# A change to a kernel

A Trainium2 kernel in raw Bass. Each change is traced through the code before it is run; then its result is given, and at the end why.

## The inputs

The reference program's inputs, by name, type and shape:

~~~text
x: float32 [32, 32, 256]
ctx_1024: float32 [32, 257, 256]
mask_BxSxS_ik0: int32 [32, 32, 32]
mask_BxS2_if0: int32 [32, 257]
L0_xattn_Wq1: float32 [256, 512]
L0_xattn_Wk1: float32 [256, 512]
L0_xattn_Wv1: float32 [256, 512]
L0_xattn_Wk2: float32 [256, 512]
L0_xattn_Wv2: float32 [256, 512]
L0_xattn_Wo: float32 [512, 256]
L0_xattn_bo: float32 [256]
L0_attn_Wq: float32 [256, 256]
L0_attn_bq: float32 [256]
L0_attn_Wk: float32 [256, 256]
L0_attn_bk: float32 [256]
L0_attn_Wv: float32 [256, 256]
L0_attn_bv: float32 [256]
L0_attn_Wg: float32 [256, 256]
L0_attn_bg: float32 [256]
L0_attn_gamma: float32 [16]
L0_ffn_gate_w: float32 [8, 256]
L0_ffn_gate_b: float32 [8]
L0_ffn_w1: float32 [8, 256, 1024]
L0_ffn_b1: float32 [8, 1024]
L0_ffn_w2: float32 [8, 1024, 256]
L0_ffn_b2: float32 [8, 256]
L0_ffn_sw1: float32 [256, 1024]
L0_ffn_sb1: float32 [1024]
L0_ffn_sw2: float32 [1024, 256]
L0_ffn_sb2: float32 [256]
L1_xattn_sa_w: float32 [6, 4, 256, 256]
L1_xattn_sa_b: float32 [6, 4, 256]
L1_xattn_ca_w: float32 [6, 4, 256, 256]
L1_xattn_ca_b: float32 [6, 4, 256]
L1_xattn_ln_g: float32 [6, 3, 256]
L1_xattn_ln_b: float32 [6, 3, 256]
L1_xattn_w1: float32 [6, 256, 1024]
L1_xattn_b1: float32 [6, 1024]
L1_xattn_w2: float32 [6, 1024, 256]
L1_xattn_b2: float32 [6, 256]
L1_attn_Wqkv: float32 [256, 768]
L1_attn_Wo: float32 [256, 256]
L1_attn_bo: float32 [256]
L1_ffn_g1: float32 [256]
L1_ffn_be1: float32 [256]
L1_ffn_mix_w: float32 [256, 256]
L1_ffn_mix_b: float32 [256]
L1_ffn_g2: float32 [256]
L1_ffn_be2: float32 [256]
L1_ffn_router_w: float32 [256, 8]
L1_ffn_w1: float32 [8, 256, 1024]
L1_ffn_b1: float32 [8, 1024]
L1_ffn_w2: float32 [8, 1024, 256]
L1_ffn_b2: float32 [8, 256]
L2_xattn_Wk: float32 [256, 256]
L2_xattn_bk: float32 [256]
L2_xattn_Wv: float32 [256, 256]
L2_xattn_bv: float32 [256]
L2_xattn_Wq: float32 [256, 256]
L2_xattn_bq: float32 [256]
L2_xattn_Woff: float32 [80, 256]
L2_xattn_boff: float32 [80]
L2_xattn_Wo: float32 [256, 256]
L2_xattn_bo: float32 [256]
L2_attn_proj_mat: float32 [16, 128]
L2_attn_Wq: float32 [256, 256]
L2_attn_bq: float32 [256]
L2_attn_Wk: float32 [256, 256]
L2_attn_bk: float32 [256]
L2_attn_Wv: float32 [256, 256]
L2_attn_bv: float32 [256]
L2_attn_Wo: float32 [256, 256]
L2_attn_bo: float32 [256]
L2_ffn_w_gate: int32 [768, 256]
L2_ffn_w_up: int32 [768, 256]
L2_ffn_w_down: int32 [256, 768]
L3_xattn_Wq: float32 [256, 256]
L3_xattn_bq: float32 [256]
L3_xattn_Wkv: float32 [512, 256]
L3_xattn_bkv: float32 [512]
L3_xattn_q_gamma: float32 [16]
L3_xattn_q_beta: float32 [16]
L3_xattn_k_gamma: float32 [16]
L3_xattn_k_beta: float32 [16]
L3_xattn_Wproj: float32 [256, 256]
L3_xattn_bproj: float32 [256]
L3_attn_a_logit: float32 [256]
L3_attn_W_dx: float32 [272, 256]
L3_attn_b_dx: float32 [256]
L3_attn_W_x: float32 [272, 256]
L3_attn_b_x: float32 [256]
L3_attn_W_gx: float32 [256, 256]
L3_attn_b_gx: float32 [256]
L3_attn_W_ga: float32 [256, 256]
L3_attn_b_ga: float32 [256]
L3_attn_W_o: float32 [256, 256]
L3_attn_b_o: float32 [256]
L3_ffn_Wq: float32 [256, 256]
L3_ffn_bq: float32 [256]
L3_ffn_Wk: float32 [256, 256]
L3_ffn_bk: float32 [256]
L3_ffn_Wv: float32 [256, 256]
L3_ffn_bv: float32 [256]
L3_ffn_Wp: float32 [256, 256]
L3_ffn_bp: float32 [256]
L3_ffn_Wr: float32 [15, 256]
L3_ffn_br: float32 [15]
L3_ffn_Ws: float32 [2, 256]
L3_ffn_bs: float32 [2]
L3_ffn_temperature: float32 [16, 1, 1]
L3_ffn_query_embedding: float32 [16, 1, 16]
~~~

## The kernel

This version passes the check below. Parts that the changes do not touch are left out, as marked.

~~~python
from contextlib import ExitStack
import numpy as np
import concourse.bass as bass
from concourse import mybir
F32 = mybir.dt.float32
I32 = mybir.dt.int32
ALU = mybir.AluOpType
ACT = mybir.ActivationFunctionType
AX = mybir.AxisListType
P = 128
NB = 32
LQ = 32
LK = 257
D = 256
DC = D // P
GB = P // LQ
NG = NB // GB
# ... lines 18 to 120 left out
    def link(ins, behind=0):
        count[0] += 1
        ins.then_inc(sem, 1)
        if count[0] > behind:
            eng.wait_ge(sem, count[0] - behind)
# ... lines 126 to 133 left out
def power(E, pool, s, n, out, x, add, exponent="minus_half"):
    pool.wait_ge(s["var_ready"], n + 1)
    E.nc.gpsimd.tensor_scalar(out, x, add, None, ALU.add).then_inc(s["added_eps"], 1)
    pool.wait_ge(s["added_eps"], n + 1)
    e = E.c(exponent)[:, 0:out.free_size()]
    if len(out.shape) == 3:
        e = e.unsqueeze(2)
    E.nc.gpsimd.tensor_tensor(out, out, e, ALU.pow).then_inc(s["power_ready"], 1)
# ... lines 142 to 145 left out
    E.nc.all_engine_barrier(sem_only=True)
def send_for(E, name, pairs):
    if name not in E.loads:
        E.loads[name] = (E.st.enter_context(E.nc.semaphore(f"{name}_weights")), len(pairs))
# ... lines 150 to 164 left out
def joint_attention(E, tag, wq, wkT, wv, wo, own_w, rows, ctx_rows, value_weights, send_later):
# ... lines 166 to 176 left out
    for it in range(T + 3):
# ... lines 178 to 188 left out
    with ExitStack() as st:
        s, handles = signals(st, nc, tag, "n_ready job_done evac_dve evac_act scores_done max_ready exp_done transposed copied_dve copied_act "
                             "pv_done heads_ready turned attn_copied x_done ctx0 ctx1 rows0 rows1 rows2 zeroed dve_step var_ready added_eps power_ready")
        def sb(name, shape):
            return st.enter_context(nc.sbuf_tensor(f"{tag}_{name}", shape, F32))
        n_sb, stats, nT, ytmp = sb("n", [P, D]), sb("stats", [P, 9]), sb("nT", [P, DC, P]), sb("ytmp", [P, D])
# ... lines 195 to 201 left out
        def wait_evacuated(eng, n):
            eng.wait_ge(s["evac_" + jobs[n][2]], evacuated[n])
        def live(K):
            return REST + dh * (K % 2), dh * (1 - K % 2)
        with nc.Block(no_gpsimd_drain=True) as block:
# ... lines 207 to 223 left out
            def _(pe):
# ... lines 225 to 230 left out
                def job(kind, arg):
# ... lines 232 to 277 left out
                def scores(K):
                    g, j = K // GB, K % GB
                    for t in range(2):
                        wait_evacuated(pe, number["QK", (g, 1, t)])
                    wait_evacuated(pe, number["k1", g])
                    await_context(g)
                    if K:
                        pe.wait_ge(s["exp_done"], 2 * K)
                    for i in range(M):
                        for t in range(2):
                            half = slice(dh * t, dh * (t + 1))
                            mm(ps[LQ * i:LQ * (i + 1), SCORE + t, 0:LQ], qT[half, g % 2, i, LQ * j:LQ * (j + 1)], KT[half, g % 2, j, i], start=True, stop=True)
                    for t in range(2):
                        for c in range(DC):
                            last = mm(ps[:, SCORE + t, LQ:KS], QK[:, g % 2, c, t, j], E.ctx[:, g % 2, c, j * LK:(j + 1) * LK], start=c == 0, stop=c == DC - 1)
                    last.then_inc(s["scores_done"], 1)
# ... lines 294 to 346 left out
            def _(dve):
# ... lines 348 to 353 left out
                def take(kind, arg):
                    n = number[kind, arg]
                    dve.wait_ge(s["job_done"], n + 1)
                    o = bank(n)
                    if kind == "q":
                        last = v.tensor_scalar(qT[:, arg % 2].rearrange("p m t -> p (m t)"), o, 0.125, None, ALU.mult)
                    elif kind == "QK":
                        g, c, t = arg
                        last = v.tensor_copy(QK[:, g % 2, c, t].rearrange("p j (i q) -> p j i q", i=M), o.rearrange("p (i j q) -> p j i q", i=M, j=GB))
                    elif kind == "PC":
                        last = v.tensor_copy(PC[:, arg % 2].rearrange("p c t x -> p (c t x)"), o)
                    elif kind == "rest":
                        if arg < 3:
                            dve.wait_ge(s["zeroed"], 3)
                        else:
                            dve.wait_ge(s["pv_done"], 2 * (arg - 3) + 2)
                        v.tensor_copy(rest[0:REST, arg % 3], o[0:REST])
                        last = v.tensor_copy(rest[dh:dh + REST, arg % 3], o[dh:dh + REST])
                    elif kind == "y":
                        dve.wait_ge(value_weights[0], 16 * value_weights[1])
                        v.tensor_tensor(ytmp[:], o[:, 0:D], rows["bo"], ALU.add).then_inc(s["evac_dve"], 1)
                        dve.wait_ge(s["evac_dve"], evacuated[n])
                        v.tensor_tensor(E.x[:, arg], ytmp[:], E.x[:, arg], ALU.add).then_inc(s["x_done"], 1)
                        dve.wait_ge(s["x_done"], arg + 1)
                        return
                    last.then_inc(s["evac_dve"], 1)
# ... lines 380 to 426 left out
            def _(act):
                a = nc.scalar.activation
                def take(kind, arg):
                    n = number[kind, arg]
                    act.wait_ge(s["job_done"], n + 1)
                    o = bank(n)
                    if kind == "n":
                        if arg:
                            act.wait_ge(s["job_done"], number["rest", 2 * arg - 1] + 1)
                        last = nc.scalar.copy(nT[:].rearrange("p c t -> p (c t)"), o[:, 0:D])
                    elif kind == "k1":
                        if arg >= 2:
                            act.wait_ge(s["scores_done"], GB * (arg - 1))
                        last = nc.scalar.copy(KT[:, arg % 2], o.rearrange("p (m j q) -> p j m q", m=M, j=GB))
                    elif kind == "QK":
                        g, c, t = arg
                        last = nc.scalar.copy(QK[:, g % 2, c, t].rearrange("p j (i q) -> p j i q", i=M), o.rearrange("p (i j q) -> p j i q", i=M, j=GB))
                    last.then_inc(s["evac_act"], 1)
# ... lines 445 to 454 left out
                def copy_transposed(K):
                    act.wait_ge(s["transposed"], K + 1)
                    if K >= 2:
                        act.wait_ge(s["pv_done"], K - 1)
                    nc.scalar.copy(pT[:, K % 2, 0].rearrange("p c t -> p (c t)"), ps[:, TURN, 0:3 * P]).then_inc(s["copied_act"], 1)
                def copy_turned(K):
                    g, j = K // GB, K % GB
                    act.wait_ge(s["turned"], K + 1)
# ... lines 463 to 477 left out
def context_attention(E, tag, wq, wk, wv, wo, rows, bq, bk, norm, last_v):
    nc, ps = E.nc, E.ps
    U = DC * GB
    KC = 2
    KW = KC * P
# ... lines 483 to 490 left out
    for it in its:
# ... lines 492 to 497 left out
        for job in placed:
# ... lines 499 to 502 left out
    for job in jobs:
        seen[job[3]] += 1
        evacuated.append(("evac_" + job[3], seen[job[3]]))
    with ExitStack() as st:
# ... lines 507 to 509 left out
        def sb(name, shape):
            return st.enter_context(nc.sbuf_tensor(f"{tag}_{name}", shape, F32))
        n_sb, stats, nT, qT = sb("n", [P, D]), sb("stats", [P, 9]), sb("nT", [P, DC, P]), sb("qT", [P, DC, P])
        qblk = sb("qblk", [P, 2, DC, GB, 2 * LQ])
        KT, V = sb("KT", [P, 2, DC, GB * KW]), sb("V", [P, 2, GB, KC, D])
# ... lines 515 to 520 left out
        sq, rstd = sb("sq", [P, 2, DC, 2 * KW]), sb("rstd", [P, DC, 2 * KW])
        last_k, last_r, less_last = sb("last_k", [P, DC, NB]), sb("last_r", [P, DC, NB]), sb("less_last", [P, DC, NB])
        def need_evacuated(eng, tile, kind, arg=None):
            name, n = evacuated[at[tile, kind, arg]]
            eng.wait_ge(s[name], n)
        def need_job(eng, tile, kind, arg=None):
            eng.wait_ge(s["job_done"], at[tile, kind, arg] + 1)
        def need(eng, name, n):
            if n > 0:
                eng.wait_ge(s[name], n)
        with nc.Block(no_gpsimd_drain=True) as blk:
# ... lines 532 to 535 left out
                        need_job(sp, tile - 2, "V", GB - 1)
# ... lines 537 to 540 left out
            def _(pe):
                mm, tr = nc.tensor.matmul, nc.tensor.transpose
                def job(n, tile, kind, arg, e):
# ... lines 544 to 588 left out
                def scores(K):
                    tile, cc, j = K // U, K % U // GB, K % GB
                    if K % U == 0:
                        need_evacuated(pe, tile, "qvar")
                        pe.wait_ge(s["keys_ready"], (tile + 1) * 2)
                    need(pe, "exp_done", 2 * K)
                    for a in range(2):
                        for r in (0, 2, 1, 3):
                            rows, half = slice(32 * r, 32 * (r + 1)), slice(64 * (r % 2), 64 * (r % 2 + 1))
                            last = mm(ps[half, r // 2, a * KW:(a + 1) * KW], qblk[rows, tile % 2, cc, j + a], KT[rows, tile % 2, cc, (j + a) * KW:(j + a + 1) * KW], start=True, stop=True)
                    last.then_inc(s["scores_done"], 1)
# ... lines 600 to 607 left out
                def values(K):
# ... lines 609 to 615 left out
                        need_evacuated(pe, tile, "V", GB - 1)
# ... lines 617 to 619 left out
                    last.then_inc(s["pv_done"], 1)
# ... lines 621 to 641 left out
            def _(dve):
# ... lines 643 to 652 left out
                def take(n, tile, kind, arg, e):
# ... lines 654 to 675 left out
                            need(dve, "pv_done", (tile - 1) * U)
# ... lines 677 to 716 left out
                def own_heads(half):
                    tile, cc = half // DC, half % DC
                    dve.wait_ge(s["pv_done"], (half + 1) * GB)
# ... lines 720 to 724 left out
                    own, last_share = blend[:, 0], blend[:, 1]
# ... lines 726 to 730 left out
                    v.tensor_tensor(at, own, last_share, ALU.add).then_inc(s["heads_ready"], 1)
# ... lines 732 to 752 left out
            def _(act):
                a = nc.scalar.activation
                def take(n, tile, kind, arg, e):
# ... lines 756 to 763 left out
                    if kind == "kvar":
# ... lines 765 to 767 left out
                        a(rstd[:, m], o, ACT.Ln, scale=1.0 / 16, bias=E.c("eps5")).then_inc(s["evac_act"], 1)
                        if m == DC - 1:
                            need_evacuated(act, tile, "kvar", arg)
                            a(rstd[:], rstd[:], ACT.Exp, scale=-0.5).then_inc(s["rstd_ready"], 1)
# ... lines 772 to 809 left out
                for it in its:
                    early = 0
                    if 0 <= it - 2 < UNITS:
                        K = it - 2
                        act.wait_ge(s["transposed"], K + 1)
                        need(act, "pv_done", K - 3)
                        nc.scalar.copy(pT[:, K % 4].rearrange("p t c x -> p (t c x)"), ps[:, TURN]).then_inc(s["copied"], 1)
                    if 0 <= it < UNITS and it % 2 == 0:
                        for b in by_unit[it][0:1]:
                            take(*b)
                        early = 1
                        exponentials(it)
                    for b in by_unit[it][early:]:
                        take(*b)
# ... lines 824 to 826 left out
def self_attention(E, tag, w, bq=None, bk=None, rope=None, unit_norm=False, query_scale=None, decay=None, bv_row=None, gate_row=None,
                   bv_cols=None, bo=None, heads_gate=None):
    nc, ps = E.nc, E.ps
    SC, VAL, RING, RB = 0, 2, 6, 2
    wq, wk, wv, wo = w
    gated = gate_row is not None
    norms = unit_norm or query_scale is not None
# ... lines 834 to 840 stand in the diff
    number = {j: i for i, j in enumerate(jobs)}
    evacuated = []
    seen = {"dve": 0, "act": 0}
    for kind, _ in jobs:
        seen[engine_of[kind]] += 1
# ... lines 846 to 856 stand in the diff
        attn, attnT = sb("attn", [2, D]), sb("attnT", [2, DC, P])
        gate = sb("gate", [3, D]) if gated else None
        if heads_gate is not None:
            y_all, share, best = sb("y_all", [NG, D + 17]), sb("share", [6, GB]), sb("best", [GB, 8])
# ... lines 861 to 863 left out
        def wait_evacuated(eng, kind, tile):
            name, n = evacuated[number[kind, tile]]
            eng.wait_ge(s[name], n)
# ... lines 867 to 873 stand in the diff
            @block.tensor
            def _(pe):
                mm, tr = nc.tensor.matmul, nc.tensor.transpose
                def job(kind, g):
# ... lines 878 to 885 left out
                    elif kind == "qk":
# ... lines 887 to 894 left out
                    elif kind == "gate":
                        for c in range(DC):
                            last = mm(o[:, 0:D], nT[:, g % 2, c], wo[:, c], start=c == 0, stop=c == DC - 1)
                    elif kind == "rot":
                        wait_evacuated(pe, "qk", g)
                        last = mm(o, E.c(rope), qk[:, g % 2].rearrange("p a b -> p (a b)"), start=True, stop=True)
# ... lines 901 to 904 left out
                def scores(g):
                    pe.wait_ge(s["qblk_ready"], g + 1)
                    if g:
                        pe.wait_ge(s["shifted" if decay is None else "pT_ready"], g)
                    for c in range(DC):
                        for j in range(GB):
                            for r in (0, 2, 1, 3):
                                rows = slice(32 * r, 32 * (r + 1))
                                last = mm(ps[64 * (r % 2):64 * (r % 2 + 1), SC + r // 2, (GB * c + j) * LQ:(GB * c + j + 1) * LQ], qblk[rows, g % 2, c, j],
                                          qk[rows, g % 2, 2 + c, LQ * j:LQ * (j + 1)], start=True, stop=True)
                    last.then_inc(s["scores_done"], 1)
                def values(g):
                    pe.wait_ge(s["pT_ready"], g + 1)
                    wait_spread(pe, g)
                    if g:
                        pe.wait_ge(s["attn_ready" if gated else "y_taken"], g)
                    for c in range(DC):
                        for t in range(2):
                            for turn in range(4):
                                for b in range(4):
                                    j, h = (b + turn) % 4, 8 * c + 4 * t + b
                                    rows, at = slice(LQ * b, LQ * (b + 1)), (8 * t + GB * c + j) * LQ
                                    last = mm(ps[LQ * j:LQ * (j + 1), VAL + b, (2 * c + t) * 16:(2 * c + t + 1) * 16], pT[rows, g % 2, at:at + LQ],
                                              V[rows, g % 3, j, 16 * h:16 * (h + 1)], start=True, stop=True)
                    last.then_inc(s["pv_done"], 1)
                def turned(g):
                    pe.wait_ge(s["attn_ready"], g + 1)
                    for c in range(DC):
                        last = tr(ps[:, VAL, P + c * P:P + (c + 1) * P], attn[:, g % 2, c * P:(c + 1) * P], E.c("ident"))
                    last.then_inc(s["turned"], 1)
                def output(g):
                    pe.wait_ge(s["attnT_ready"], g + 1)
                    for c in range(DC):
                        last = mm(ps[:, VAL + 1, P:P + D], attnT[:, g % 2, c], wo[:, c], start=c == 0, stop=c == DC - 1)
                    if heads_gate is not None:
                        for c in range(DC):
                            last = mm(ps[:, VAL + 1, P + D:P + D + 17], attnT[:, g % 2, c], E.small("Wrs")[:, c], start=c == 0, stop=c == DC - 1)
                    last.then_inc(s["y_ready"], 1)
                job("n", 0)
# ... lines 944 to 965 stand in the diff
            def _(dve):
                v = nc.vector
                link = chain(dve, s["dve_step"])
                def statistics(g):
                    link(v.bn_stats(stats[:, g, 0:6], E.x[:, g]))
                    v.bn_aggr(stats[:, g, 6:8], stats[:, g, 0:6]).then_inc(s["var_ready"], 1)
                def normalise(g):
                    dve.wait_ge(s["power_ready"], g + 1)
# ... lines 974 to 976 left out
                def shift(g):
                    dve.wait_ge(s["scores_done"], g + 1)
                    both = ps[:, SC:SC + 2, 0:8 * LQ].rearrange("p t (a k) -> p t a k", k=LQ)
                    if decay is not None:
                        for t in range(2):
                            last = v.tensor_tensor(probs[:, g % 2, t].rearrange("p (c j) k -> p c j k", c=DC), both[:, t].rearrange("p (c j) k -> p c j k", c=DC),
                                                   decay[:, t].unsqueeze(2).to_broadcast([P, DC, GB, LQ]), ALU.mult)
                        link(last)
                        if g >= 2:
                            dve.wait_ge(s["pv_done"], g - 1)
                        v.transpose(pT[:, g % 2], probs[:, g % 2].rearrange("p t a k -> p (t a k)")).then_inc(s["pT_ready"], 1)
                        return
                    link(v.tensor_reduce(top[:], both, AX.X, ALU.max))
                    v.tensor_tensor(probs[:, g % 2], both, top[:].unsqueeze(3).to_broadcast([P, 2, 8, LQ]), ALU.subtract).then_inc(s["shifted"], 1)
                def divide(g):
# ... lines 992 to 995 left out
                    if g >= 2:
                        dve.wait_ge(s["pv_done"], g - 1)
                    v.transpose(pT[:, g % 2], probs[:, g % 2].rearrange("p t a k -> p (t a k)")).then_inc(s["pT_ready"], 1)
# ... lines 999 to 1013 stand in the diff
                        wait_evacuated(dve, "qk", g)
                    v.tensor_tensor(tmp[:, 0:norm_cols], q2, q2, ALU.mult).then_inc(s["squared"], 1)
# ... lines 1016 to 1021 stand in the diff
                            link(v.tensor_scalar(qk[:, g % 2, m], qk[:, g % 2, m], query_scale[0][:, m:m + 1], query_scale[1][:, m:m + 1], ALU.add, ALU.mult))
                def two_heads(g):
                    for m in range(DC):
                        last = v.tensor_tensor(qblk[:, g % 2, m].rearrange("p j (h q) -> p j h q", h=2), qk[:, g % 2, m].rearrange("p (j q) -> p j q", j=GB).unsqueeze(2).to_broadcast([P, GB, 2, LQ]),
                                               E.c("qmask32").unsqueeze(1).unsqueeze(3).to_broadcast([P, GB, 2, LQ]), ALU.mult)
                    last.then_inc(s["qblk_ready"], 1)
                def gate_input(g):
                    wait_job(dve, "gate", g)
                    v.tensor_tensor(gate[:, g % 3], bank(number["gate", g])[:, 0:D], gate_row, ALU.add).then_inc(s["evac_dve"], 1)
                def gated_sum(g):
                    dve.wait_ge(s["pv_done"], g + 1)
                    dve.wait_ge(s["gate_ready"], g + 1)
                    heads = "p (a b d) -> p b a d"
                    v.tensor_tensor(attn[:, g % 2].rearrange(heads, a=4, b=4), ps[:, VAL:VAL + 4, 0:64].rearrange("p b (a d) -> p b a d", d=16),
                                    gate[:, g % 3].rearrange(heads, a=4, b=4), ALU.mult).then_inc(s["attn_ready"], 1)
                    dve.wait_ge(s["attn_ready"], g + 1)
                    link(v.tensor_tensor(E.x[:, g], E.x[:, g], attn[:, g % 2], ALU.add))
                def take_output(g):
                    dve.wait_ge(s["y_ready"], g + 1)
                    y = attn[:, g % 2]
                    v.tensor_tensor(y, ps[:, VAL + 1, P:P + D], bo, ALU.add).then_inc(s["y_taken"], 1)
                    dve.wait_ge(s["y_taken"], g + 1)
                    link(v.tensor_tensor(E.x[:, g], E.x[:, g], y, ALU.add))
                def gate_heads(i):
                    logits = y_all[:, GB * i:GB * (i + 1), D:D + 17]
                    dve.wait_ge(s["y_taken"], GB * (i + 1))
                    link(v.tensor_tensor(logits, logits, heads_gate.unsqueeze(1).to_broadcast([P, GB, 17]), ALU.add))
# ... lines 1049 to 1051 left out
                    for lo, hi, k in parts:
                        last = v.tensor_tensor(logits[:, :, lo:hi], logits[:, :, lo:hi], share[:, k].unsqueeze(2).to_broadcast([P, GB, hi - lo]), ALU.subtract)
                        last.then_inc(s["scored"], 1)
                    dve.wait_ge(s["gate_exp"], i + 1)
# ... lines 1056 to 1070 left out
                        link(v.tensor_tensor(E.x[:, GB * i + g], E.x[:, GB * i + g], y, ALU.add))
                statistics(0)
                statistics(1)
                normalise(0)
# ... lines 1075 to 1082 stand in the diff
                        gate_heads((it - 3) // GB)
                    if tile_in(it) and bv_row is not None:
                        take_values(it)
                    if tile_in(it) and rope:
# ... lines 1087 to 1092 stand in the diff
                        divide(it - 1)
                    if tile_in(it - 2) and gated:
                        gated_sum(it - 2)
                    if tile_in(it + 2):
                        normalise(it + 2)
                    if tile_in(it + 3):
                        statistics(it + 3)
# ... lines 1100 to 1119 stand in the diff
                def take(kind, g):
                    if engine_of[kind] != "act":
                        return
                    o = bank(number[kind, g])
                    wait_job(act, kind, g)
                    if kind == "n":
                        last = nc.scalar.copy(nT[:, g % 2].rearrange("p c t -> p (c t)"), o[:, 0:D])
                    elif kind == "qk":
                        if g >= 2:
                            act.wait_ge(s["scores_done"], g - 1)
                        if bq is None:
                            last = nc.scalar.copy(qk[:, g % 2].rearrange("p a b -> p (a b)"), o)
                        else:
                            for i in range(4):
                                b = (bq, bk)[i // 2]
# ... lines 1135 to 1141 stand in the diff
                            act.wait_ge(s["qblk_ready"], g)
                        a(rstd[:, 0:norm_cols], o[:, 0:norm_cols], ACT.Ln, bias=E.c("eps6" if unit_norm else "zero")).then_inc(s["evac_act"], 1)
                        wait_evacuated(act, "norm", g)
                        a(rstd[:, 0:norm_cols], rstd[:, 0:norm_cols], ACT.Exp, scale=-0.5).then_inc(s["rstd_ready"], 1)
                        return
                    last.then_inc(s["evac_act"], 1)
# ... lines 1148 to 1151 left out
                def heads(g):
                    act.wait_ge(s["pv_done"], g + 1)
                    if g >= 2 and heads_gate is None:
                        act.wait_ge(s["y_taken"], g - 1)
                    nc.scalar.copy(attn[:, g % 2].rearrange("p (a b d) -> p b a d", a=4, b=4), ps[:, VAL:VAL + 4, 0:64].rearrange("p b (a d) -> p b a d", d=16)).then_inc(s["attn_ready"], 1)
                def turned(g):
                    act.wait_ge(s["turned"], g + 1)
                    if g >= 2:
                        act.wait_ge(s["y_ready"], g - 1)
                    for c in range(DC):
                        o = ps[:, VAL, P + c * P:P + (c + 1) * P]
                        last = nc.scalar.copy(attnT[:, g % 2, c], o) if bv_cols is None else a(attnT[:, g % 2, c], o, ACT.Identity, bias=bv_cols[:, c:c + 1])
                    last.then_inc(s["attnT_ready"], 1)
                def keep_output(g):
                    act.wait_ge(s["y_ready"], g + 1)
                    nc.scalar.copy(y_all[:, g], ps[:, VAL + 1, P:P + D + 17]).then_inc(s["y_taken"], 1)
                def exponentiate_odds(i):
                    act.wait_ge(s["scored"], 2 * (i + 1))
                    a(odds[:], y_all[:, GB * i:GB * (i + 1), D:D + 17], ACT.Exp).then_inc(s["gate_exp"], 1)
                if norms:
                    nc.scalar.preload_act_table_set("natural_log_exp_and_others")
                take("n", 0)
                for it in range(NG + 3):
                    if tile_in(it):
# ... lines 1176 to 1198 stand in the diff
    HALVES = [range(0, NG // 2), range(NG // 2, NG)]
    with ExitStack() as st:
        s, handles = signals(st, nc, tag, "n_ready nT_psum nT_ready dve_step var_ready added_eps power_ready")
        n_sb = st.enter_context(nc.sbuf_tensor(f"{tag}_n8", [P, NG, D], F32))
        stats = st.enter_context(nc.sbuf_tensor(f"{tag}_stats", [P, NG, 9], F32))
        with nc.Block(no_gpsimd_drain=True) as block:
# ... lines 1205 to 1212 left out
            def _(pool):
                for i, tiles in enumerate(HALVES):
                    power(E, pool, s, i, stats[:, tiles[0]:tiles[-1] + 1, 8:9], stats[:, tiles[0]:tiles[-1] + 1, 7:8], 1e-5)
# ... lines 1216 to 1221 left out
            def _(dve):
                v = nc.vector
                link = chain(dve, s["dve_step"])
                for tiles in HALVES:
# ... lines 1226 to 1230 left out
                    last.then_inc(s["var_ready"], 1)
                for i, tiles in enumerate(HALVES):
                    dve.wait_ge(s["power_ready"], i + 1)
# ... lines 1234 to 1236 left out
def mlp_block(E, s, bufs, nT, steps, chunks, func, glu=False, loads=(), norm=None):
# ... lines 1238 to 1242 left out
    with nc.Block(no_gpsimd_drain=True) as block:
# ... lines 1244 to 1304 left out
        def _(dve):
            v = nc.vector
            link = chain(dve, s["dve_step"])
            def add(i):
# ... lines 1309 to 1317 left out
                if norm:
# ... lines 1319 to 1329 left out
                    last.then_inc(s["var_ready"], 1)
                    dve.wait_ge(s["power_ready"], i + 1)
# ... lines 1332 to 1351 left out
def expert_layer(E, tag, w12, b1, func, gating, pre=None, shared=None, behind=None, norm_to=None):
# ... lines 1353 to 1357 left out
    TURNS, MIXED, LOGITS, RANKS, COMB, Y = ([0, 1] if pre else [0, 1, 2, 3]), [2, 3, 6, 7], 4, 5, 4, 6
# ... lines 1359 to 1366 left out
    with ExitStack() as st:
# ... lines 1368 to 1370 left out
        def sb(name, shape, dt=F32, rows=P):
            return st.enter_context(nc.sbuf_tensor(f"{tag}_{name}", [rows] + shape, dt))
        n_sb, nT, stats = sb("n8", [NG, D]), sb("nT", [DC, NG * P]), sb("stats", [NG, 9])
# ... lines 1374 to 1386 left out
        with nc.Block(no_gpsimd_drain=True) as block:
            @block.sync
            def _(sp):
# ... lines 1390 to 1402 left out
                for b in range(NBLK + 2):
# ... lines 1404 to 1414 left out
                    if b >= 2:
                        sp.wait_ge(s["y_ready"], b - 1)
# ... lines 1417 to 1422 left out
            def _(pe):
                mm, tr = nc.tensor.matmul, nc.tensor.transpose
                def turn_rows(kind, g):
# ... lines 1426 to 1431 left out
                    last.then_inc(s["turned"], 1)
# ... lines 1433 to 1495 left out
                def down(n):
# ... lines 1497 to 1503 left out
                    if n >= 2:
                        pe.wait_ge(*((s["y_ready"], n - 2 - T + 1) if n - 2 >= T else (s["added"], n - 1)))
# ... lines 1506 to 1546 left out
            def _(pool):
                made = 0
                def norm(tiles):
# ... lines 1550 to 1731 left out
                        v.tensor_copy(y[:, b % 2], ps[:, Y + (n - 1) % 2, 0:D]).then_inc(s["y_ready"], 1)
# ... lines 1733 to 1783 left out
def decoder_layers(E, A):
    nc, ps = E.nc, E.ps
    KC = 2
    VC = GB * KC
    KW = KC * P
# ... lines 1789 to 1814 left out
    with ExitStack() as st:
# ... lines 1816 to 1818 left out
        def sb(name, shape):
            return st.enter_context(nc.sbuf_tensor(f"layers_{name}", [P] + shape, F32))
        nT, qT, qblk = sb("nT", [DC, P]), sb("qT", [DC, P]), sb("qblk", [2, DC, GB, 2 * LQ])
        KT, V = sb("KT", [2, DC, GB * KW]), sb("V", [2, VC, D])
# ... lines 1823 to 1832 left out
        stats = {k: sb(f"stats_{k}", [9]) for k in ("ca", "sa", "dm")}
# ... lines 1834 to 1849 left out
        for job in jobs:
# ... lines 1851 to 1853 left out
        for n, job in enumerate(jobs):
# ... lines 1855 to 1860 left out
        def need_evacuated(eng, pos, kind, arg=None):
            name, n = evacuated[at[pos, kind, arg]]
            eng.wait_ge(s[name], n)
        def need_job(eng, pos, kind, arg=None):
# ... lines 1865 to 1875 left out
        with nc.Block(no_gpsimd_drain=True) as blk:
# ... lines 1877 to 1912 left out
            def _(pe):
                mm, tr = nc.tensor.matmul, nc.tensor.transpose
                def job(n, step, u, kind, arg, engine):
# ... lines 1916 to 1996 left out
                def scores(k, pos, cc, j):
                    tile = pos % NG
                    if k % U == 0:
                        pe.wait_ge(s["qblk_ready"], pos + 1)
                        need_evacuated(pe, pos, "K", (DC - 1, 1))
                    need(pe, "exp_done", 2 * k)
                    for a in range(2):
                        for r in (0, 2, 1, 3):
                            rows, half = slice(32 * r, 32 * (r + 1)), slice(64 * (r % 2), 64 * (r % 2 + 1))
                            last = mm(ps[half, r // 2, a * KW:(a + 1) * KW], qblk[rows, tile % 2, cc, j + a], KT[rows, tile % 2, cc, (j + a) * KW:(j + a + 1) * KW], start=True, stop=True)
                    last.then_inc(s["scores_done"], 1)
# ... lines 2008 to 2041 left out
            def _(dve):
                v = nc.vector
                link = chain(dve, s["dve_step"])
                norms = [0]
# ... lines 2046 to 2061 left out
                def take(n, step, u, kind, arg, engine):
# ... lines 2063 to 2085 left out
                    else:
                        norm = {"Y": "ca", "S7": "sa", "D3": "dm"}[kind]
# ... lines 2088 to 2103 left out
                def own_heads(k, pos, cc, j):
# ... lines 2105 to 2110 left out
                    own, last_share = blend[:, 0], blend[:, 1]
# ... lines 2112 to 2172 left out
            def _(act):
                a = nc.scalar.activation
                def take(n, step, u, kind, arg, engine):
# ... lines 2176 to 2296 left out
NS = NK * LQ
def sampled_attention(E, A, pack, bo):
# ... lines 2299 to 2313 left out
    for it in range(last_step + 1):
# ... lines 2315 to 2332 left out
    with ExitStack() as st:
# ... lines 2334 to 2336 left out
        def sb(name, shape, dt=F32):
            return st.enter_context(nc.sbuf_tensor(f"l2x_{name}", shape, dt))
        mask_ints, mask = sb("mask_ints", [NB, LK], I32), sb("mask", [NB, LK])
        count, diag, length, inverse = sb("count", [NB, 1]), sb("diag", [NB, NB]), sb("length", [P, NB]), sb("inverse", [P, NB])
        n_sb, stats, nT, ytmp = sb("n", [P, D]), sb("stats", [P, 9]), sb("nT", [P, DC, P]), sb("ytmp", [P, D])
        loc, turns, ix = sb("loc", [80, P]), sb("turns", [80, P]), sb("ix", [80, 2, 2, P])
        edge, own = sb("edge", [P, 2, NS]), sb("own", [P, 4, NB])
# ... lines 2344 to 2357 left out
        def wait_evacuated(eng, n):
            eng.wait_ge(s["evac_" + jobs[n][2]], evacuated[n])
        with nc.Block(no_gpsimd_drain=True) as blk:
# ... lines 2361 to 2411 left out
            def _(pe):
# ... lines 2413 to 2437 left out
                def job(kind, arg):
# ... lines 2439 to 2489 left out
            def _(dve):
# ... lines 2491 to 2502 left out
                def take(kind, g):
                    dve.wait_ge(s["job_done"], number[kind, g] + 1)
                    return bank(number[kind, g])
# ... lines 2506 to 2553 left out
                    v.tensor_tensor(e3, e3, top[:].unsqueeze(1).to_broadcast([P, NK, LQ]), ALU.add).then_inc(s["scored"], 1)
# ... lines 2555 to 2569 left out
                    v.tensor_reduce(attnT[:, g % 2, :, LQ * j:LQ * (j + 1)], av.rearrange("p (g k q) -> p g q k", g=4, k=NK), AX.X, ALU.add).then_inc(s["attn_ready"], 1)
# ... lines 2571 to 2645 left out
            def _(act):
# ... lines 2647 to 2655 left out
                def take(kind, arg):
                    n = number[kind, arg]
                    act.wait_ge(s["job_done"], n + 1)
                    if kind == "n":
                        dst, src = nT[:].rearrange("p c t -> p (c t)"), bank(n)[:, 0:D]
                    else:
                        K, c = arg
                        if K >= NKV:
                            act.wait_ge(s["skv_done"], K - NKV + 1)
                        dst, src = KV[:, K % NKV, c], bank(n)
                    nc.scalar.copy(dst, src).then_inc(s["evac_act"], 1)
# ... lines 2667 to 2740 left out
def fourier_attention(E, w, rows, bq, bk, proj):
# ... lines 2742 to 2748 left out
    with ExitStack() as st:
        s, handles = signals(st, nc, "four", "n_ready nT_psum nT_ready qk_psum qk_ready v_psum v_ready p_done turns_ready rounded frac_ready sin_ready abs_ready cos_ready "
                             "scores_done masked o_done o_ready oT_psum oT_ready y_ready x_done dve_step var_ready added_eps power_ready")
        def sb(name, shape):
            return st.enter_context(nc.sbuf_tensor(f"four_{name}", [P] + shape, F32))
        n_sb, stats, nT = sb("n", [2, D]), sb("stats", [NG, 9]), sb("nT", [DC, P])
        qk, v_sb = sb("qk", [2, 4, P]), sb("v", [2, D])
        turns, frac, rnd = sb("turns", [2, 1024]), sb("frac", [2, 1024]), sb("rnd", [1024])
        sin, cos, sc, o_sb, oT, ytmp = sb("sin", [2, 1024]), sb("cos", [2, 1024]), sb("sc", [2, 4, P]), sb("o", [D]), sb("oT", [DC, P]), sb("ytmp", [D])
        half_pi = sb("half_pi", [1])
        fill(E, "four", [(half_pi[:], float(np.pi / 2))])
        with nc.Block(no_gpsimd_drain=True) as block:
            @block.tensor
            def _(pe):
# ... lines 2763 to 2794 left out
                def scores(hc):
                    pe.wait_ge(s["sin_ready"], hc + 1)
                    pe.wait_ge(s["cos_ready"], hc + 1)
                    if hc >= 2:
                        pe.wait_ge(s["masked"], hc - 1)
                    for a in range(4):
                        for i, f in enumerate((cos, sin)):
                            last = mm(ps[:, 4 + hc % 2, a * P:(a + 1) * P], f[:, hc % 2, 512 + a * P:512 + (a + 1) * P], f[:, hc % 2, a * P:(a + 1) * P], start=i == 0, stop=i == 1)
                    last.then_inc(s["scores_done"], 1)
# ... lines 2804 to 2822 left out
                def output(g):
# ... lines 2824 to 2826 left out
                    last.then_inc(s["y_ready"], 1)
# ... lines 2828 to 2853 left out
            def _(dve):
                v = nc.vector
                link = chain(dve, s["dve_step"])
                def statistics(g):
                    link(v.bn_stats(stats[:, g, 0:6], E.x[:, g]))
                    v.bn_aggr(stats[:, g, 6:8], stats[:, g, 0:6]).then_inc(s["var_ready"], 1)
                def normalise(g):
                    dve.wait_ge(s["power_ready"], g + 1)
# ... lines 2862 to 2882 left out
                def output(g):
                    dve.wait_ge(s["y_ready"], g + 1)
# ... lines 2885 to 2912 left out
            def _(act):
# ... lines 2914 to 2938 left out
                for k in range(ALL):
# ... lines 2940 to 2945 left out
                    a(cos[:, k % 2], turns[:, k % 2], ACT.Sin, scale=-TURN, bias=half_pi[:]).then_inc(s["cos_ready"], 1)
# ... lines 2947 to 2959 left out
def gated_mlp(E, w_ints, up, down):
    nc = E.nc
    HC = HID // P
    with ExitStack() as st:
        s, handles = signals(st, nc, "glu", MLP_SIGNALS)
        t, pre = signals(st, nc, "deq", "scaled")
        nT = st.enter_context(nc.sbuf_tensor("glu_nT", [P, DC, NG * P], F32))
# ... lines 2967 to 2977 left out
        mlp_block(E, s, (hid, sil), nT, steps, HC, None, glu=True)
        end_round(nc, handles)
def gated_recurrence(E, w, rows):
# ... lines 2981 to 2984 left out
    with ExitStack() as st:
        def sb(name, shape):
            return st.enter_context(nc.sbuf_tensor(f"rec_{name}", [P] + shape, F32))
# ... lines 2988 to 2993 left out
        with nc.Block(no_gpsimd_drain=True) as block:
            @block.tensor
            def _(pe):
# ... lines 2997 to 3013 left out
                for half in range(2):
                    pe.wait_ge(s["scan_done"], half + 1)
                    for t in range(HALF // P):
# ... lines 3017 to 3026 left out
                        last.then_inc(s["y_ready"], 1)
# ... lines 3028 to 3045 left out
            def _(dve):
# ... lines 3047 to 3050 left out
                v.tensor_scalar(keep[:], keep[:], -1.0, 1.0, ALU.mult, ALU.add).then_inc(s["var_ready"], 1)
                dve.wait_ge(s["power_ready"], 1)
# ... lines 3053 to 3072 left out
                for n in range(NG):
                    dve.wait_ge(s["y_ready"], n + 1)
# ... lines 3075 to 3101 left out
def build(nc, A, only=None):
    with ExitStack() as st:
        def sb(name, shape, dt=F32):
            return st.enter_context(nc.sbuf_tensor(name, shape, dt))
        E = Core()
        E.nc, E.st, E.loads = nc, st, {}
        E.ps = st.enter_context(nc.psum_tensor("banks", [P, 8, 512], F32))
        E.x, E.h = sb("x_state", [P, NG, D]), sb("h_state", [P, NG, D])
        E.z = E.h
        E.ctx = sb("ctx_tiles", [P, 2, DC, CT])
        E.ctx_dram = A["ctx"]
        E.wA, E.wB, E.wC = sb("weights_a", [P, WA]), sb("weights_b", [P, WB]), sb("weights_c", [P, WC])
        E.rA, E.rB, E.rC = (sb(f"rows_{k}", [P, ROW, D]) for k in "abc")
# ... lines 3115 to 3118 left out
        E.last = sb("last_keys", [P, DC, NB])
        proj = sb("proj", [P, 8, P])
        E.cols = cols
        E.c = lambda n: const[:, CONST_AT[n][0]:sum(CONST_AT[n])]
        E.col = lambda n: cols[:, COL_AT[n][0]:sum(COL_AT[n])]
        E.small = lambda n: small[:, SMALL_AT[n][0]:sum(SMALL_AT[n])].rearrange("p (c n) -> p c n", c=DC)
        E.short = lambda n: short[:, SHORT_AT[n][0]:sum(SHORT_AT[n])]
        def cut(w, at, names, out=D):
# ... lines 3127 to 3142 left out
        ints.append((E.wB[:, 0:2 * HID].bitcast(I32).rearrange("p (c n) -> p c n", c=HID // P), chunked(A["w_down"])))
        def at(pairs):
            return [p[0] for p in pairs]
        E.sorted_rows = nc.dram_tensor("sorted_rows", (NBLK, P, D), F32).ap()
# ... lines 3147 to 3152 stand in the diff
        send_for(E, "L0x", [(E.ctx[:, 0], A["ctx"][0]), wv2, wv1, (L0x_wo, chunked(A["L0_xattn_Wo"]))] + rows(E.rA, 0, ["L0_xattn_bo"]))
        fill(E, "proj", [(proj[:], 0.0), (E.h[:], 0.0)])
        await_weights(E, "first")
        run = lambda n: only is None or n in only
# ... lines 3157 to 3166 left out
        E.layer = layer_buffers(E, sb)
# ... lines 3168 to 3170 left out
        if run(1):
            fill(E, "floor", [(E.layer.floor[:], -10000.0)])
            prepare_decay(E, gamma_sb, decay)
            self_attention(E, "l0a", at(L0a), bq=E.col("L0_attn_bq"), bk=E.col("L0_attn_bk"), rope="rot_pairs", decay=decay.rearrange("p (t c) k -> p t c k", t=2),
# ... lines 3175 to 3205 left out
        if run(8):
            gate, up, down = [i[0].bitcast(F32) for i in ints]
            gated_mlp(E, list(zip((gate, up, down), at(ints))), [gate, up], down)
        await_weights(E, "L3x")
        if run(9):
            with ExitStack() as own:
                cw = [own.enter_context(nc.sbuf_tensor(f"centred{i}", [P, DC, D], F32)) for i in range(2)]
                cb = own.enter_context(nc.sbuf_tensor("centred_bias", [P, 4], F32))
                last_v = own.enter_context(nc.sbuf_tensor("last_values", [P, DC, NB], F32))
                wq, wk, wv, wp = at(L3x)
                prepare_centred(E, (wq, wk), cw, (E.col("L3_xattn_bq"), E.col("L3_xattn_bkv")[:, 0:2]), cb, wv, E.col("L3_xattn_bkv")[:, 2:4], last_v)
                context_attention(E, "l3x", cw[0][:], cw[1][:], wv, wp, {"bv": E.rB[:, 0], "bo": E.rB[:, 1]}, bq=cb[:, 0:2], bk=cb[:, 2:4],
                                norm=[E.col(n) for n in ("q_gamma", "q_beta", "k_gamma", "k_beta")], last_v=last_v)
# ... lines 3219 to 3299 left out
~~~

## The check

Each version is built for the chip and then run in the instruction-level simulator with its race detector on. The run must end, and the outputs must be finite and agree with the reference within bounds. A version can fail by a data race, a semaphore race, a deadlock, NaN or inf, wrong values, a read of memory that it has not written, or a refusal by the build. The simulator fills memory that was never written with NaN and refuses most reads of bytes that still belong to an earlier tile. The race detector takes semaphore waits and drains, with what follows from them, as order. Queue order serves between TensorE's matmuls and transposes, except in the row-tile case below; on another engine it does not order a compute instruction's write after an earlier compute instruction's read, whatever the distance. It also counts as data races, when nothing orders them, two engines on one PSUM bank and 32-partition quadrant, reads included; two matmuls from different row tiles of one tiling mode into one bank and quadrant; and two Pool instructions in which different Q7 cores both read or both write the same 16 partitions, the cores being counted from each operand's start partition. A wait on an engine's compute instruction covers its earlier compute instructions. Most reads of SBUF or PSUM bytes last written under another tensor's name are refused, padding included.

## Change 1, to the kernel above

~~~diff
--- before.py
+++ after.py
@@ -834,7 +834,7 @@
     norm_cols = 4 * P if unit_norm else 2 * P
     engine_of = {"n": "act", "qk": "act", "v": "dve" if bv_row is not None else "act",
                  "rot": "dve", "gate": "dve", "norm": "act"}
-    kinds = ["qk", "v"] + (["rot"] if rope else []) + (["gate"] if gated else []) + ["n"] + (["norm"] if norms else [])
+    kinds = ["qk", "n", "v"] + (["rot"] if rope else []) + (["gate"] if gated else []) + (["norm"] if norms else [])
     jobs = [("n", 0)]
     for step in range(NG):
         jobs += [(k, step + (k == "n")) for k in kinds if k != "n" or step + 1 < NG]
@@ -846,11 +846,12 @@
         evacuated.append(("evac_" + engine_of[kind], seen[engine_of[kind]]))
     with ExitStack() as st:
         s, handles = signals(st, nc, tag, "n_ready job_done evac_dve evac_act rotated squared logs rstd_ready qblk_ready scores_done shifted exp_done pT_ready "
-                             "pv_done attn_ready turned attnT_ready y_ready y_taken gate_in gate_ready scored gate_exp v_spread0 v_spread1 dve_step var_ready added_eps power_ready")
+                             "pv_done attn_ready cosine_ready turned attnT_ready y_ready y_taken gate_in gate_ready scored gate_exp v_stored v_spread0 v_spread1 dve_step var_ready added_eps power_ready")
         def sb(name, shape):
             return st.enter_context(nc.sbuf_tensor(f"{tag}_{name}", [P] + shape, F32))
         n_sb, stats, nT, qk = sb("n", [2, D]), sb("stats", [NG, 9]), sb("nT", [2, DC, P]), sb("qk", [2, 4, P])
         tmp, rstd = sb("tmp", [4 * P]), sb("rstd", [4 * P])
+        turned_qk = sb("turned_qk", [4 * P]) if rope else None
         V_own = sb("V_own", [2, D])
         V, qblk = sb("V", [3, GB, D]), sb("qblk", [2, DC, GB, 2 * LQ])
         probs, pT, top, total = sb("probs", [2, 2, 8, LQ]), sb("pT", [2, 16 * LQ]), sb("max", [2, 8]), sb("sum", [2, 8])
@@ -867,7 +868,7 @@
         def wait_job(eng, kind, tile):
             eng.wait_ge(s["job_done"], number[kind, tile] + 1)
         def wait_spread(eng, tile):
-            eng.wait_ge(s[f"v_spread{tile % 2}"], 16 * GB * 4 * (tile // 2 + 1))
+            eng.wait_ge(s[f"v_spread{tile % 2}"], 16 * 4 * (tile // 2 + 1))
         def tile_in(g):
             return 0 <= g < NG
         with nc.Block(no_gpsimd_drain=True) as block:
@@ -944,22 +945,22 @@
                 for it in range(NG + 2):
                     if tile_in(it):
                         job("qk", it)
-                    if tile_in(it - 1):
-                        scores(it - 1)
+                    if tile_in(it + 1):
+                        job("n", it + 1)
                     if tile_in(it):
                         job("v", it)
                         if rope:
                             job("rot", it)
+                    if tile_in(it - 1):
+                        scores(it - 1)
                     if tile_in(it - 2):
                         values(it - 2)
                     if tile_in(it) and gated:
                         job("gate", it)
+                    if tile_in(it) and norms:
+                        job("norm", it)
                     if tile_in(it - 2) and not gated:
                         turned(it - 2)
-                    if tile_in(it + 1):
-                        job("n", it + 1)
-                    if tile_in(it) and norms:
-                        job("norm", it)
                     if tile_in(it - 2) and not gated:
                         output(it - 2)
             @block.vector
@@ -999,15 +1000,17 @@
                 def take_values(g):
                     wait_job(dve, "v", g)
                     if g >= 2:
-                        wait_spread(dve, g - 2)
+                        dve.wait_ge(s["v_stored"], 16 * (g - 1))
                     v.tensor_tensor(V_own[:, g % 2], bank(number["v", g])[:, 0:D], bv_row, ALU.add).then_inc(s["evac_dve"], 1)
                 def rotate(g):
                     wait_job(dve, "rot", g)
-                    q4, t4 = qk[:, g % 2].rearrange("p a (j q) -> p (a j) q", j=GB), tmp.rearrange("p (a q) -> p a q", q=LQ)
+                    q4 = qk[:, g % 2].rearrange("p a b -> p (a b)")
+                    t4 = tmp.rearrange("p (a q) -> p a q", q=LQ)
                     v.tensor_tensor(t4, bank(number["rot", g]).rearrange("p (a q) -> p a q", q=LQ), E.c("sin").unsqueeze(1).to_broadcast([P, 16, LQ]), ALU.mult).then_inc(s["evac_dve"], 1)
-                    link(v.tensor_tensor(q4, q4, E.c("cos").unsqueeze(1).to_broadcast([P, 16, LQ]), ALU.mult))
                     wait_evacuated(dve, "rot", g)
-                    link(v.tensor_tensor(q4, q4, t4, ALU.add))
+                    dve.wait_ge(s["cosine_ready"], g + 1)
+                    v.tensor_tensor(q4, turned_qk[:], tmp[:], ALU.add).then_inc(s["rotated"], 1)
+                    dve.wait_ge(s["rotated"], g + 1)
                 def square(g):
                     q2 = qk[:, g % 2].rearrange("p a b -> p (a b)")[:, 0:norm_cols]
                     if not rope:
@@ -1016,6 +1019,15 @@
                 def scale(g):
                     q2 = qk[:, g % 2].rearrange("p a b -> p (a b)")[:, 0:norm_cols]
                     dve.wait_ge(s["rstd_ready"], g + 1)
+                    if unit_norm:
+                        own = qk[:, g % 2, 2:4].rearrange("p a b -> p (a b)")
+                        v.tensor_tensor(own, own, rstd[:, 2 * P:4 * P], ALU.mult)
+                        for h in range(2):
+                            last = v.scalar_tensor_tensor(qblk[:, g % 2].rearrange("p m j (h q) -> p m j h q", h=2)[:, :, :, h],
+                                                          qk[:, g % 2, 0:2].rearrange("p m (j q) -> p m j q", j=GB), E.c("qmask32")[:, h:h + 1],
+                                                          rstd[:, 0:2 * P].rearrange("p (m j q) -> p m j q", m=DC, j=GB), ALU.mult, ALU.mult)
+                        last.then_inc(s["qblk_ready"], 1)
+                        return
                     link(v.tensor_tensor(q2, q2, rstd[:, 0:norm_cols], ALU.mult))
                     if query_scale is not None:
                         for m in range(DC):
@@ -1075,8 +1087,6 @@
                 normalise(1)
                 statistics(2)
                 for it in range(NG + 3):
-                    if tile_in(it - 1):
-                        shift(it - 1)
                     if tile_in(it - 3) and not gated and heads_gate is None:
                         take_output(it - 3)
                     if heads_gate is not None and it - 3 in (GB - 1, NG - 1):
@@ -1087,6 +1097,8 @@
                         rotate(it)
                     if tile_in(it) and norms:
                         square(it)
+                    if tile_in(it - 1):
+                        shift(it - 1)
                     if tile_in(it) and gated:
                         gate_input(it)
                     if tile_in(it - 1) and decay is None:
@@ -1100,20 +1112,29 @@
                     if tile_in(it):
                         if norms:
                             scale(it)
-                        two_heads(it)
+                        if not unit_norm:
+                            two_heads(it)
             @block.sync
             def _(sp):
                 for g in range(NG):
                     wait_evacuated(sp, "v", g)
+                    sp.dma_start(E.value_rows[g], V_own[:, g % 2]).then_inc(s["v_stored"], 16)
+                    sp.wait_ge(s["v_stored"], 16 * (g + 1))
                     if g >= 3:
                         sp.wait_ge(s["pv_done"], g - 2)
-                    for j in range(GB):
-                        for b in range(4):
-                            sp.dma_start(V[LQ * b:LQ * (b + 1), g % 3, j], V_own[LQ * j:LQ * (j + 1), g % 2]).then_inc(s[f"v_spread{g % 2}"], 16)
+                    for b in range(4):
+                        sp.dma_start(V[LQ * b:LQ * (b + 1), g % 3], E.value_rows[g].rearrange("(j p) d -> p j d", j=GB)).then_inc(s[f"v_spread{g % 2}"], 16)
             @block.gpsimd
             def _(pool):
-                for g in range(NG):
-                    power(E, pool, s, g, stats[:, g, 8:9], stats[:, g, 7:8], 1e-5)
+                for g in range(NG + 3):
+                    if g < NG:
+                        power(E, pool, s, g, stats[:, g, 8:9], stats[:, g, 7:8], 1e-5)
+                    if rope and g >= 3:
+                        wait_evacuated(pool, "qk", g - 3)
+                        if g >= 4:
+                            pool.wait_ge(s["rotated"], g - 3)
+                        nc.gpsimd.tensor_tensor(turned_qk.rearrange("p (a q) -> p a q", q=LQ), qk[:, (g - 3) % 2].rearrange("p a (j q) -> p (a j) q", j=GB),
+                                                E.c("cos").unsqueeze(1).to_broadcast([P, 16, LQ]), ALU.mult).then_inc(s["cosine_ready"], 1)
             @block.scalar
             def _(act):
                 a = nc.scalar.activation
@@ -1135,7 +1156,7 @@
                                 last = a(qk[:, g % 2, i], o[:, i * P:(i + 1) * P], ACT.Identity, bias=b[:, i % 2:i % 2 + 1])
                     elif kind == "v":
                         if g >= 2:
-                            wait_spread(act, g - 2)
+                            act.wait_ge(s["v_stored"], 16 * (g - 1))
                         last = nc.scalar.copy(V_own[:, g % 2], o[:, 0:D])
                     elif kind == "norm":
                         if g:
@@ -1176,23 +1197,23 @@
                         take("qk", it)
                     if tile_in(it - 3) and heads_gate is not None:
                         keep_output(it - 3)
+                    if heads_gate is not None and it - 3 in (GB - 1, NG - 1):
+                        exponentiate_odds((it - 3) // GB)
+                    if tile_in(it + 1):
+                        take("n", it + 1)
+                    if tile_in(it):
+                        take("v", it)
                     if tile_in(it - 1) and decay is None:
                         exponentials(it - 1)
-                    if heads_gate is not None and it - 3 in (GB - 1, NG - 1):
-                        exponentiate_odds((it - 3) // GB)
-                    if tile_in(it):
-                        take("v", it)
                     if tile_in(it - 2) and not gated:
                         heads(it - 2)
                     if tile_in(it) and gated:
                         wait_evacuated(act, "gate", it)
                         a(gate[:, it % 3], gate[:, it % 3], ACT.Silu).then_inc(s["gate_ready"], 1)
+                    if tile_in(it) and norms:
+                        take("norm", it)
                     if tile_in(it - 2) and not gated:
                         turned(it - 2)
-                    if tile_in(it + 1):
-                        take("n", it + 1)
-                    if tile_in(it) and norms:
-                        take("norm", it)
         end_round(nc, handles)
 def feature_major(E, tag, nT):
     nc, ps = E.nc, E.ps
@@ -3147,6 +3168,7 @@
         E.scattered = st.enter_context(nc.semaphore("rows_scattered"))
         E.gathered = [st.enter_context(nc.semaphore(f"rows_gathered_{g}")) for g in range(NG)]
         E.sorted_out = nc.dram_tensor("sorted_out", (NBLK, P, D), F32).ap()
+        E.value_rows = nc.dram_tensor("value_rows", (NG, P, D), F32).ap()
         E.positions = nc.dram_tensor("positions", (2, NG, GB, 16 * NK * LQ), F32).ap()
         wk2T, wv2, wq1, wk1, wv1 = L0x
         send_for(E, "first", [(E.x[:], A["x"].rearrange("(g p) d -> p g d", p=P)), (const[:], A["const"]), wq1, wk2T, wk1])
~~~

### Trace

**Step 1. The diff, hunk by hunk.**
- `kinds`: "n" moves after "qk", so `number`, `evacuated` and the bank ring change.
- Signals and buffers: `cosine_ready` and `v_stored` are new, and `turned_qk` is [P, 512] when `rope`.
- `wait_spread`: the target per tile drops from 256 to 64.
- PE loop: n(it+1) goes second, scores after rot, norm before turned.
- `take_values`: now waits on `v_stored`.
- `rotate`: the cosine product leaves the Vector engine, and the add reads `turned_qk` and `tmp` and increments `rotated`.
- `scale`: a `unit_norm` path writes the keys and `qblk`.
- Vector loop: `shift(it-1)` moves after rotate and square, and `two_heads` is skipped for `unit_norm`.
- sync: values go through DRAM `value_rows`, one store and four loads per tile.
- gpsimd: the loop runs NG+3 trips, with the cosine product of tile g-3 after `power(g)`.
- ACT: the "v" wait and the loop order change.
- `build`: declares `E.value_rows`.

**Step 2. Does the job numbering agree with the engines' order?** The list is n0, then qk0, n1, v0, rot0, gate0, norm0, qk1, n2. PE issues `job("n", 0)`, then qk, n(it+1), v, rot, gate, norm. ACT takes qk, n, v, norm, and the Vector engine takes v, rot, gate. At it = 7 the list omits n(8), and `tile_in(it + 1)` omits it too. All three sequences match.

**Step 3. nT slots.** ACT writes nT(it+1) into slot (it+1)%2 after `wait_job(act, "n", it+1)`. The earlier readers of that slot are qk, v and gate of tile it-1. All of them precede n(it+1) in PE order, and the Trainium skill (tensor engine) says matmuls complete in program order. For it = 1, nT(2) overwrites slot 0 after gate(0). The `wait_job` line closes it.

**Step 4. turned_qk, tmp and qk.** The Pool writes `turned_qk` for tile t after `wait_evacuated(pool, "qk", t)` and, from t = 1, `rotated >= t`. The Vector engine reads it after `cosine_ready >= t+1`. That wait, together with `wait_job(dve, "rot", g)`, also covers the Pool's and PE's reads of `qk` before the add overwrites it. `tmp` is written, then waited for by `wait_evacuated(dve, "rot", g)`. The data order is sound where it is reached. The Pool operands are all SBUF, so they are legal.

**Step 5. Can the Pool reach the first cosine product?** The Pool body is:
`if g < NG: power(E, pool, s, g, ...)`, then `if rope and g >= 3: ...cosine_ready`.
NG = NB // GB = 32 // 4 = 8. Trips g = 0, 1, 2 run only power and wait for `var_ready` 1, 2, 3. Tile 0's cosine product belongs to trip g = 3. There `power` runs first, and its first line is `pool.wait_ge(s["var_ready"], n + 1)` with n = 3, so it needs `var_ready >= 4`.

The printed increment of `var_ready` in this function is in `statistics(g)`, one per call. The Vector engine's prologue is `statistics(0)`, `statistics(1)`, `normalise(0)`, `normalise(1)`, `statistics(2)`. That leaves `var_ready` = 3. The normalise calls need `power_ready` 1 and 2, which Pool trips 0 and 1 give.

Vector trip it = 0 then runs take_values(0) if there is a bias row, and `rotate(0)`. That waits for job rot0, writes t4, waits for its evacuation, and meets `dve.wait_ge(s["cosine_ready"], g + 1)`, which needs 1. `statistics(it + 3)`, here `statistics(3)`, comes later in the same trip, behind that wait.

So the Vector engine waits for `cosine_ready` 1 before it issues `statistics(3)`, while the Pool waits for `var_ready` 4 before it issues the product that increments `cosine_ready`. Neither value can arrive. No DMA or other engine increments either semaphore in the printed lines.

**Step 6. Is the path taken, and could an unseen line break the cycle?** The call "l0a" passes `rope="rot_pairs"`, so `rotate` and the Pool product are both active. The prologue and the loop's end are printed. Lines left out in `normalise` belong to a function whose job is to write `n_sb`. A middle trip has the same shape: rotate(2) needs Pool trip 5, hence `var_ready` 6, hence statistics(5), near the end of Vector trip 2. At it = 5 the Pool trip is g = 8, where power is skipped, so only tiles 0 to 4 carry the cycle. Tile 0 meets it first.

**Step 7. How far do the others get?** PE issues n0, qk0, n1, v0, rot0. In trip 1, n(2) needs normalise(2), which sits behind rotate(0) on the Vector queue. scores(0) needs `qblk_ready` 1, also behind it. ACT and sync finish tile 0's work and wait. Apart from the Pool, everything stops in trip 0 or 1.

**Step 8. V_own and value_rows.** For tile g the store waits for the evacuation, and the loads follow `sp.wait_ge(s["v_stored"], 16 * (g + 1))`. One store is in flight at a time, so that count is exact. The write of V_own(g) waits for `16 * (g - 1)`, meaning store g-2 has landed. Each load takes [(j p) d] to [32, 4, 256] with partitions from dim 0 on the SBUF side, which is legal. Four loads give 64 per tile, equal to `16 * 4`.

**Step 9. v_spread across tiles of one parity.** Before the change, V_own(2) could not be written until spread 0 was complete. Now it waits only for `v_stored`. Sync's `pv_done` wait starts at g = 3, so tile 2's loads may be in flight with tile 0's, both incrementing `v_spread0`. PE's values(0) waits for 64, which a mixture can meet. The Trainium skill (DMA page) warns of two DMAs in flight sharing one semaphore. This is a second fault, a semaphore race, but it needs tile 2's v job, which step 7 shows is never issued in "l0a".

**Step 10. The unit_norm scale.** The key product overwrites `own` after `rstd_ready`, which follows PE's norm job and thus square's read. `scalar_tensor_tensor` writes [P, 2, 4, 32] per h with a [P, 1] mask column, all in SBUF. The increment on the last one covers the key product too, and scores waits for it. The `qblk` slot was freed by the `scores_done` wait in `shift(it-1)`, which still precedes scale. Whether a caller passes `query_scale` together with `unit_norm` is in left-out lines.

**Step 11. Space.** `turned_qk` adds 2 KiB per partition, and the total cannot be formed from the printed lines.

**Step 12. Weighing.** The wait cycle in step 5 is independent of timing and comes at the first rotated tile of the first layer's self-attention. The shared `v_spread` count depends on reaching tile 2 and so lies behind it. The forecast is a hang: the Vector engine at `cosine_ready >= 1` and the Pool at `var_ready >= 4`.

Verdict before the run: it deadlocks (chance of passing: 3 in 100).

### Result

The version deadlocked.

~~~text
DeadlockException: Deadlock detected!
simulate(): machine quiescent with 18 timeline(s) still parked — deadlock:
  core 0 I-4126: parked on SemWait { wait: SyncWait { sync_type: semaphore, id: 146, ant_name: Some("l0a_evac_dve"), wait_mode: sem_ge_imm, wait_value: Some(3), wait_reg: None }, receive_overhead_ns: 12 }
  core 0 I-5099: parked on SemWait { wait: SyncWait { sync_type: semaphore, id: 159, ant_name: Some("l0a_cosine_ready"), wait_mode: sem_ge_imm, wait_value: Some(1), wait_reg: None }, receive_overhead_ns: 7 }
  core 0 I-5332: parked on SemWait { wait: SyncWait { sync_type: semaphore, id: 146, ant_name: Some("l0a_evac_dve"), wait_mode: sem_ge_imm, wait_value: Some(4), wait_reg: None }, receive_overhead_ns: 0 }
  core 0 I-5400: parked on SemWait { wait: SyncWait { sync_type: semaphore, id: 172, ant_name: Some("l0a_var_ready"), wait_mode: sem_ge_imm, wait_value: Some(4), wait_reg: None }, receive_overhead_ns: 35 }
  core 0 I-5454: parked on SemWait { wait: SyncWait { sync_type: semaphore, id: 146, ant_name: Some("l0a_evac_dve"), wait_mode: sem_ge_imm, wait_value: Some(3), wait_reg: None }, receive_overhead_ns: 8 }
[cut]
~~~

## Trying a fix

Step 5 found this cycle: the Vector engine parks at `l0a_cosine_ready` 1, Pool at `l0a_var_ready` 4. The cut message names no engines. Issuing `cosine_ready` work before `power` breaks it. Step 9's hidden fault also needs tile g-2's spread completed before tile g's loads.

~~~diff
--- before.py
+++ after.py
@@ -1121,4 +1121,6 @@
                     sp.dma_start(E.value_rows[g], V_own[:, g % 2]).then_inc(s["v_stored"], 16)
                     sp.wait_ge(s["v_stored"], 16 * (g + 1))
+                    if g >= 2:
+                        wait_spread(sp, g - 2)
                     if g >= 3:
                         sp.wait_ge(s["pv_done"], g - 2)
@@ -1128,6 +1130,4 @@
             def _(pool):
                 for g in range(NG + 3):
-                    if g < NG:
-                        power(E, pool, s, g, stats[:, g, 8:9], stats[:, g, 7:8], 1e-5)
                     if rope and g >= 3:
                         wait_evacuated(pool, "qk", g - 3)
@@ -1136,4 +1136,6 @@
                         nc.gpsimd.tensor_tensor(turned_qk.rearrange("p (a q) -> p a q", q=LQ), qk[:, (g - 3) % 2].rearrange("p a (j q) -> p (a j) q", j=GB),
                                                 E.c("cos").unsqueeze(1).to_broadcast([P, 16, LQ]), ALU.mult).then_inc(s["cosine_ready"], 1)
+                    if g < NG:
+                        power(E, pool, s, g, stats[:, g, 8:9], stats[:, g, 7:8], 1e-5)
             @block.scalar
             def _(act):
~~~

Cosine product t now needs only power t+2, whose statistics come near the end of Vector trip t-1 or in the prologue, so rotate(t) can proceed and statistics(t+3) follows. The new `wait_spread` on sync makes each parity's count exact and depends only on issued loads, so it adds no cycle. The remaining risk is a fault in left-out lines or later layers, such as the reordered Vector and ACT work, which the first run never reached. Chance of passing: 82 in 100.

The patched version passed the check.

The pass confirms that the cycle is gone (not run on a chip). The added `wait_spread` hunk was not tested alone, and the code suggests it asks for more order than needed, so "Step 9's hidden fault" is unproven. "needs only power t+2" is false: product t also waits for qk's evacuation and, from tile 1, `rotated`; tiles 6 and 7 have no such power. The Pool's cosine product, the reordering and the DRAM route all stay.

## Why change 1 failed

The rule comes from the code, with the Trainium skill's statement of one instruction stream per engine: a wait holds what is queued behind it. Before the change `rotate` did the cosine product on the Vector engine, so `rotate` waited for no product of the Pool. A chip would hang too, since both waits are unsatisfiable on any timing; not run there.

The trace in hindsight. The forecast was right, by the right cause. Step 5 decided it, and step 6's bound of tiles 0 to 4 recounts correctly. Step 6 took the left-out lines of `normalise` on trust; the message bears that out. Step 10 left open whether a caller combines `query_scale` with `unit_norm`. Step 7 is too strong where it says that ACT finishes tile 0's work. The message's `l0a_evac_dve` 4 fits sync's wait for v1 if the gate job counts too (v0, rot0, gate0, v1). A wait at 3 then fits `wait_evacuated(act, "gate", it)` for tile 0, so ACT probably stopped before that tile's `ACT.Silu`; this is inferred, since the message names no engines.

Step 9 went too far in calling the shared `v_spread` count a second fault. It overlooked what `sp.wait_ge(s["v_stored"], 16 * (g + 1))` does for the loads: sync issues tile 2's only after tile 1's store, queued behind tile 0's loads, has completed. The Trainium skill (DMA page) says that each engine's increment lands only after that engine's earlier writes, so if the 128-partition store uses all 16 engines, as that page gives for such a tile, tile 0's loads have landed by then. The patched version adds a wait there, so its pass does not decide the point.

To carry over. When work moves to another engine's in-order queue, list that queue's waits ahead of each moved instruction and check that none of their increments depends, through any engine, on the moved instruction's result.
